# A change to a kernel

A Trainium2 kernel in raw Bass. Each change is traced through the code before it is run; then its result is given, and at the end why.

## The inputs

From the reference program:

~~~python
kernel_name = 'mk_seq_postln_d1_jaxref_r8_b0e0e8'
~~~

The reference program's inputs, by name, type and shape:

~~~text
L0_attn_x: float32 [16, 256, 256]
L0_attn_Wu: float32 [256, 256]
L0_attn_bu: float32 [256]
L0_attn_Wv: float32 [256, 256]
L0_attn_bv: float32 [256]
L0_attn_Wg1: float32 [64, 256]
L0_attn_bg1: float32 [64]
L0_attn_Wg2: float32 [256, 64]
L0_attn_bg2: float32 [256]
L0_attn_conv_w: float32 [256, 1, 3]
L0_attn_conv_b: float32 [256]
L0_ffn_w_gate_up: float32 [2048, 256]
L0_ffn_w_proj: float32 [256, 1024]
~~~

## The kernel

This version passes the check below. Parts that the changes do not touch are left out, as marked.

~~~python
from contextlib import ExitStack
import concourse.bass as bass
from concourse import mybir
ALU = mybir.AluOpType
ACT = mybir.ActivationFunctionType
AX_X = mybir.AxisListType.X
F32 = mybir.dt.float32
F32R = mybir.dt.float32r
BF16 = mybir.dt.bfloat16
F16 = mybir.dt.float16
P = 128
LN_EPS = 1e-5
RMS_EPS = 2.0 ** -23
GROUP = 64
ROUND = 1.5 * 2.0 ** 23
def linear_attention_ternary_ffn(nc, x, Wu, bu, Wv, bv, Wg1, bg1, Wg2, bg2, conv_w, conv_b,
                                 w_gate_up, w_proj, out):
    batches, L, D = x.shape
    R = Wu.shape[0]
    DH = Wg1.shape[0]
    H = w_proj.shape[1]
    UB = 2
    UT = UB * L
    UNITS = batches // UB
    KD, KR, KH = D // P, R // P, H // P
    TT = UT // P
    QP = 4
    QB = KH // QP
    PP = 2
    QCOL = 2 * QB * D
    QG = QCOL // GROUP
    assert UT == 512 and D == 256 and R == D and 2 * DH == P and UNITS % 2 == 0
    assert H == QCOL and PP * P == D
    x_units = x.rearrange("(n b) (t p) d -> n p (b t) d", b=UB, p=P)
    out_units = out.rearrange("(n b) (t p) d -> n p (b t) d", b=UB, p=P)
    with ExitStack() as ctx:
        def sb(name, shape, dt=F32):
            return ctx.enter_context(nc.sbuf_tensor(name, shape, dt))
        def sem(name):
            return ctx.enter_context(nc.semaphore(name))
# ... lines 41 to 43 left out
        minus_half = sb("minus_half", [P, TT])
        restart = sb("restart", [P, KR * UT])
        wu_nat = sb("wu_nat", [P, KR, D])
        wv_nat = sb("wv_nat", [P, KR, D])
        wg1_nat = sb("wg1_nat", [P, D])
        wg2_nat = sb("wg2_nat", [P, KR, 2, DH])
        bu_sb, bv_sb, bg2_sb = (sb(n, [P, KR]) for n in ("bu_sb", "bv_sb", "bg2_sb"))
        bg2_half = sb("bg2_half", [P, KR])
        bg1_sb = sb("bg1_sb", [P, 1])
        cw_sb = sb("cw_sb", [P, KD, 3])
        cw_mid = sb("cw_mid", [P, KD])
        cb_sb = sb("cb_sb", [P, KD])
        wuT_hi, wuT_lo = sb("wuT_hi", [P, KD, R], F32R), sb("wuT_lo", [P, KD, R], F32R)
        wvT_hi, wvT_lo = sb("wvT_hi", [P, KD, R], F32R), sb("wvT_lo", [P, KD, R], F32R)
        wg1T_hi, wg1T_lo = sb("wg1T_hi", [P, KD, P], F32R), sb("wg1T_lo", [P, KD, P], F32R)
        wg2T_hi, wg2T_lo = sb("wg2T_hi", [P, KR, P], F32R), sb("wg2T_lo", [P, KR, P], F32R)
        wgu_nat = sb("wgu_nat", [P, QP, 2 * QB, D])
        wp_nat = sb("wp_nat", [P, PP, H])
        w_bf = sb("w_bf", [P, QP + PP, QCOL], BF16)
        w_t = sb("w_t", [P, QP + PP, QCOL], BF16)
        w_sum = sb("w_sum", [P, QG])
        w_scale = sb("w_scale", [P, QP + PP, QG], BF16)
# ... lines 66 to 91 left out
        SQ = 4
# ... lines 93 to 100 left out
        ps_attn = ctx.enter_context(nc.psum_tensor("ps_attn", [P, 2, UT], F32))
        ps_gu = ctx.enter_context(nc.psum_tensor("ps_gu", [P, 2, 2, UT], F32))
        ps_down = ctx.enter_context(nc.psum_tensor("ps_down", [P, TT, D], F32))
        gu_pairs = [ps_gu[:, 0], ps_gu[:, 1], ps_down[:].rearrange("p (s a) d -> p s (a d)", s=2)]
        ps_ytok = ps_gu[:, 0].rearrange("p a b -> p (a b)").rearrange("p (t d) -> p t d", d=D)
        ps_x1T = ps_attn
        w_pairs = [gu_pairs[n] for n in (1, 2, 2, 0, 1, 0)]
        ps_ss = ps_gu[:, 1, 0, 0:2 * TT].rearrange("p (t e) -> p t e", e=2)
        ident_zero, ident_ready = sem("ident_zero"), sem("ident_ready")
        consts_dve, restart_ready, bias_ready = sem("consts_dve"), sem("restart_ready"), sem("bias_ready")
        x_in = [sem("x_in_even"), sem("x_in_odd")]
        w_small_in, wu_in, wv_in, wg_in, proj_in = (sem(n) for n in ("w_small_in", "wu_in", "wv_in", "wg_in", "proj_in"))
        gu_in = [sem(f"gu_in{q}") for q in range(QP)]
        wa_turned, wa_hi, wa_lo = sem("wa_turned"), sem("wa_hi"), sem("wa_lo")
        w_cast, w_chain, w_ternary, w_scaled, w_diff = (sem(n) for n in ("w_cast", "w_chain", "w_ternary", "w_scaled", "w_diff"))
        w_turned, w_evac = sem("w_turned"), sem("w_evac")
        scale_top, scale_all, alpha_ready = sem("scale_top"), sem("scale_all"), sem("alpha_ready")
        x_turned, x_copied, x_hi, x_lo = sem("x_turned"), sem("x_copied"), sem("x_hi"), sem("x_lo")
        conv_mid, conv_tap = sem("conv_mid"), sem("conv_tap")
        h1_mm, h1_relu, h1_hi, h1_lo = sem("h1_mm"), sem("h1_relu"), sem("h1_hi"), sem("h1_lo")
        gate_mm, gate_tanh, gate_ready = sem("gate_mm"), sem("gate_tanh"), sem("gate_ready")
        u_mm, ug_made, cum_made = sem("u_mm"), sem("ug_made"), sem("cum_made")
        v_mm, vg_made, go_made = sem("v_mm"), sem("vg_made"), sem("go_made")
        go_hi, go_lo_first, go_lo_second = sem("go_hi"), sem("go_lo_first"), sem("go_lo_second")
        uv_mm, y_made, y_turned = sem("uv_mm"), sem("y_made"), sem("y_turned")
        bn1_stats, bn1_mom, bn1_veps = sem("bn1_stats"), sem("bn1_mom"), sem("bn1_veps")
        bn1_rstd, bn1_shift, x1_norm = sem("bn1_rstd"), sem("bn1_shift"), sem("x1_norm")
        x1_turned, x1_hi, x1_lo = sem("x1_turned"), sem("x1_hi"), sem("x1_lo")
        gu_mm, silu_made, h_made, h_hi, h_lo = (sem(n) for n in ("gu_mm", "silu_made", "h_made", "h_hi", "h_lo"))
        sq_made, sq_added, sqs_hi, sqs_lo = sem("sq_made"), sem("sq_added"), sem("sqs_hi"), sem("sqs_lo")
        ss_mm, down_mm, rms_based, rms_ready = sem("ss_mm"), sem("down_mm"), sem("rms_based"), sem("rms_ready")
        z_made, bn2_stats, bn2_mom, bn2_veps = sem("z_made"), sem("bn2_stats"), sem("bn2_mom"), sem("bn2_veps")
        bn2_rstd, bn2_shift, out_norm = sem("bn2_rstd"), sem("bn2_shift"), sem("out_norm")
        out_free = sem("out_free")
        def turned(bank, at):
            return bank[:, at:at + 2 * P].rearrange("p (k r) -> p k r", k=KD)
# ... lines 137 to 139 left out
        def before(k):
            return k - 3 if k >= 3 else max(m for m in range(KH) if m % 3 == k % 3) - KH
        def later(u):
            return not isinstance(u, int) or u > 0
        block = ctx.enter_context(nc.Block())
        @block.sync
        def _(sp):
            def load_x(j, c):
                u = 2 * j + c
                if not isinstance(u, int) or u >= 2:
                    sp.wait_ge(x_turned, u - 1)
                sp.dma_start(x_tok[:, c % 2], x_units[u]).then_inc(x_in[c % 2], 16)
            def store(j, c):
                u = 2 * j + c
                sp.wait_ge(out_norm, TT * (u + 1))
                sp.dma_start(out_units[u], out_tok[:]).then_inc(out_free, 16)
            load_x(0, 0)
            sp.dma_start(wg1_nat[0:DH, :], Wg1).then_inc(wg_in, 16)
            sp.dma_start(wg1_nat[DH:P, :], Wg1).then_inc(wg_in, 16)
            for e in range(2):
                sp.dma_start(wg2_nat[:, :, e], Wg2.rearrange("(c p) h -> p c h", p=P)).then_inc(wg_in, 16)
            rows = w_gate_up.rearrange("(s q b p) d -> q p s b d", s=2, q=QP, p=P)
            for q in range(QP):
                for s in range(2):
                    sp.dma_start(wgu_nat[:, q, s * QB:(s + 1) * QB], rows[q, :, s]).then_inc(gu_in[q], 16)
            load_x(0, 1)
            sp.dma_start(wp_nat[:], w_proj.rearrange("(c p) h -> p c h", p=P)).then_inc(proj_in, 16)
            load_x(1, 0)
            load_x(1, 1)
            with sp.Fori(0, UNITS // 2 - 2) as j:
                for c in range(2):
                    load_x(j, c + 4)
                    store(j, c)
            for u in range(UNITS - 4, UNITS):
                store(0, u)
            sp.wait_ge(out_free, 16 * (UNITS + 1))
        @block.gpsimd
        def _(pool):
            nc.gpsimd.memset(ident[:], 0.0).then_inc(ident_zero, 1)
            nc.gpsimd.memset(ident_bf[:], 0.0).then_inc(ident_zero, 1)
            pool.wait_ge(ident_zero, 2)
            for m in (ident, ident_bf):
                nc.gpsimd.affine_select(out=m[:], in_=m[:], compare_op=ALU.not_equal, fill=1.0, base=0,
                                        pattern=[[-1, P]], channel_multiplier=1).then_inc(ident_ready, 1)
            small = [(bu_sb[:], bu.rearrange("(c p) -> p c", p=P)), (bv_sb[:], bv.rearrange("(c p) -> p c", p=P)),
                     (bg2_sb[:], bg2.rearrange("(c p) -> p c", p=P)), (cb_sb[:], conv_b.rearrange("(c p) -> p c", p=P)),
                     (cw_sb[:], conv_w.rearrange("(c p) o k -> p c (o k)", p=P)),
                     (bg1_sb[0:DH, :], bg1.rearrange("(p o) -> p o", o=1)),
                     (bg1_sb[DH:P, :], bg1.rearrange("(p o) -> p o", o=1))]
            with nc.allow_non_contiguous_dma(reason="a few small vectors, one value per partition"):
                for dst, src in small:
                    pool.dma_start(dst, src).then_inc(w_small_in, 16)
            def finish_weights(q):
                pool.wait_ge(w_ternary, q + 1)
                t = w_t[:, q].rearrange("p (g e) -> p g e", e=GROUP)
                nc.gpsimd.tensor_tensor(t, t, w_scale[:, q].unsqueeze(2).to_broadcast([P, QG, GROUP]),
                                        ALU.mult).then_inc(w_scaled, 1)
                pool.wait_ge(w_scaled, q + 1)
                nc.gpsimd.tensor_tensor(w_t[:, q], w_t[:, q], w_bf[:, q], ALU.subtract).then_inc(w_diff, 1)
            def ln1_root(j, c):
                pool.wait_ge(bn1_veps, 2 * j + c + 1)
                nc.gpsimd.tensor_tensor(rstd1[:], veps1[:], minus_half[:], ALU.pow).then_inc(bn1_rstd, 1)
            def ln2_root(j, c):
                pool.wait_ge(bn2_veps, 2 * j + c + 1)
                nc.gpsimd.tensor_tensor(rstd2[:], veps2[:], minus_half[:], ALU.pow).then_inc(bn2_rstd, 1)
            def rms_root(j, c):
                pool.wait_ge(rms_based, 2 * j + c + 1)
                nc.gpsimd.tensor_tensor(rms_inv[:], rms_base[:], minus_half[:], ALU.pow).then_inc(rms_ready, 1)
            def add_square(j, c, k):
                u = 2 * j + c
                pool.wait_ge(sq_made, KH * u + k + 1)
                if k > 1:
                    pool.wait_ge(sq_added, (KH - 1) * u + k - 1)
                elif later(u):
                    pool.wait_ge(sqs_lo, u)
                first = sq[:, 0] if k == 1 else sq_sum[:]
                nc.gpsimd.tensor_tensor(sq_sum[:], first, sq[:, k % SQ], ALU.add).then_inc(sq_added, 1)
            def split_go(j, c):
                u = 2 * j + c
                pool.wait_ge(go_hi, KR * (u + 1))
                if later(u):
                    pool.wait_ge(uv_mm, KD * u)
                nc.gpsimd.tensor_tensor(goT_lo[:, 1], goT[:, 1], goT_hi[:, 1].bitcast(F32),
                                        ALU.subtract).then_inc(go_lo_second, 1)
            def first_part(j, c):
                if later(2 * j + c):
                    ln2_root(j, c - 1)
                add_square(j, c, 1)
            def second_part(j, c, attn=True):
                add_square(j, c, 2)
                if attn:
                    split_go(j, c + 1)
                add_square(j, c, 3)
                for k in range(4, KH - 1):
                    add_square(j, c, k)
                if attn:
                    ln1_root(j, c + 1)
                add_square(j, c, KH - 1)
                rms_root(j, c)
            pool.wait_ge(consts_dve, 3)
            finish_weights(0)
            finish_weights(1)
            ln1_root(0, 0)
            pool.wait_ge(scale_top, 1)
            nc.gpsimd.partition_all_reduce(top[:, 1:2], top[:, 0:1], P, bass.bass_isa.ReduceOp.max).then_inc(scale_all, 1)
            for q in range(2, QP + PP):
                finish_weights(q)
            first_part(0, 0)
            with pool.Fori(0, UNITS // 2 - 1) as j:
                for c in range(2):
                    second_part(j, c)
                    first_part(j, c + 1)
            second_part(0, UNITS - 2)
            first_part(0, UNITS - 1)
            second_part(0, UNITS - 1, attn=False)
            ln2_root(0, UNITS - 1)
        @block.scalar
        def _(act):
            act.dma_start(wu_nat[:], Wu.rearrange("(c p) d -> p c d", p=P)).then_inc(wu_in, 16)
            act.dma_start(wv_nat[:], Wv.rearrange("(c p) d -> p c d", p=P)).then_inc(wv_in, 16)
            def round_weights(n):
                act.wait_ge(wa_turned, n + 1)
                for dst, src in wa_parts[n]:
                    nc.scalar.activation(dst[0][:], src, ACT.Copy).then_inc(wa_hi, 1)
            def cast_weights(q):
                src = wgu_nat[:, q].rearrange("p b d -> p (b d)") if q < QP else wp_nat[:, q - QP]
                if q < QP:
                    act.wait_ge(gu_in[q], 32)
                else:
                    act.wait_ge(proj_in, 16)
                nc.scalar.activation(w_bf[:, q], src, ACT.Copy).then_inc(w_cast, 1)
            def evacuate_gate_up(q):
                act.wait_ge(w_turned, q + 1)
                for k in range(KD):
                    src = w_pairs[q][:, k].rearrange("p (s m) -> p s m", s=2)
                    dst = wguT[:, k].rearrange("p (s q m) -> p s q m", s=2, q=QP)[:, :, q]
                    nc.scalar.activation(dst, src, ACT.Copy).then_inc(w_evac, 1)
            def evacuate_proj(q):
                act.wait_ge(w_turned, QP + q + 1)
                nc.scalar.activation(wpT[:, :, q * P:(q + 1) * P], w_pairs[QP + q].rearrange("p a (k m) -> p (a k) m", m=P),
                                     ACT.Copy).then_inc(w_evac, 1)
            def copy_x(j, c):
                u = 2 * j + c
                act.wait_ge(x_turned, u + 1)
                if later(u):
                    act.wait_ge(x_lo, u)
                    act.wait_ge(conv_tap, 2 * KD * u)
                nc.scalar.activation(xT[:], ps_attn[:], ACT.Copy).then_inc(x_copied, 1)
            def round_x(j, c):
                u = 2 * j + c
                act.wait_ge(x_copied, u + 1)
                if later(u):
                    act.wait_ge(v_mm, u)
                nc.scalar.activation(xT_hi[:], xT[:], ACT.Copy).then_inc(x_hi, 1)
            def conv_middle(j, c):
                u = 2 * j + c
                if later(u):
                    act.wait_ge(y_made, KD * u)
                else:
                    act.wait_ge(bias_ready, 2)
                for k in range(KD):
                    nc.scalar.activation(convT[:, k], xT[:, k], ACT.Identity, bias=cb_sb[:, k:k + 1],
                                         scale=cw_mid[:, k:k + 1]).then_inc(conv_mid, 1)
            def relu_h1(j, c):
                u = 2 * j + c
                act.wait_ge(h1_mm, u + 1)
                if later(u):
                    act.wait_ge(h1_lo, u)
                nc.scalar.activation(h1[:], ps_attn[:, 0], ACT.Relu, bias=bg1_sb[:, 0:1]).then_inc(h1_relu, 1)
                act.wait_ge(h1_relu, u + 1)
                if later(u):
                    act.wait_ge(gate_mm, u)
                nc.scalar.activation(h1_parts[:], h1[:], ACT.Copy).then_inc(h1_hi, 1)
            def tanh_gates(j, c):
                u = 2 * j + c
                act.wait_ge(gate_mm, u + 1)
                if later(u):
                    act.wait_ge(vg_made, KR * u)
                for m in range(KR):
                    nc.scalar.activation(gateT[:, m], ps_attn[:, m], ACT.Tanh, bias=bg2_half[:, m:m + 1],
                                         scale=0.5).then_inc(gate_tanh, 1)
            def round_go(j, c):
                u = 2 * j + c
                if later(u):
                    act.wait_ge(uv_mm, KD * u)
                for m in range(KR):
                    act.wait_ge(go_made, KR * u + m + 1)
                    nc.scalar.activation(goT_hi[:, m], goT[:, m], ACT.Copy).then_inc(go_hi, 1)
            def normalize1(j, c):
                u = 2 * j + c
                act.wait_ge(bn1_shift, u + 1)
                for t in range(TT):
                    nc.scalar.activation(x1_tok[:, c % 2, t], ps_ytok[:, t], ACT.Identity, bias=shift1[:, t:t + 1],
                                         scale=rstd1[:, t:t + 1]).then_inc(x1_norm, 1)
            def round_x1(j, c):
                u = 2 * j + c
                if later(u):
                    act.wait_ge(gu_mm, KH * u)
                for k in range(KD):
                    act.wait_ge(x1_turned, KD * u + k + 1)
                    nc.scalar.activation(x1T_hi[:, k], ps_x1T[:, k], ACT.Copy).then_inc(x1_hi, 1)
            def silu_gate(j, c, k):
                u = 2 * j + c
                act.wait_ge(gu_mm, KH * u + k + 1)
                if k >= 3 or later(u):
                    act.wait_ge(h_made, KH * u + before(k) + 1)
                nc.scalar.activation(silu[:, k % 3], gu_pairs[k % 3][:, 0], ACT.Silu).then_inc(silu_made, 1)
# ... lines 347 to 357 left out
            def round_square_sum(j, c):
                u = 2 * j + c
                act.wait_ge(sq_added, (KH - 1) * (u + 1))
                nc.scalar.activation(sq_hi[:], sq_sum[:], ACT.Copy).then_inc(sqs_hi, 1)
            def normalize2(j, c):
                u = 2 * j + c
                act.wait_ge(bn2_shift, u + 1)
                act.wait_ge(out_free, 16 * (u + 1))
                for t in range(TT):
                    nc.scalar.activation(out_tok[:, t], z[:, t], ACT.Identity, bias=shift2[:, t:t + 1],
                                         scale=rstd2[:, t:t + 1]).then_inc(out_norm, 1)
            def first_part(j, c, attn=True):
                if attn:
                    relu_h1(j, c + 1)
                silu_gate(j, c, 0)
                silu_gate(j, c, 1)
                if attn:
                    tanh_gates(j, c + 1)
                round_h(j, c, 0)
                silu_gate(j, c, 2)
                round_h(j, c, 1)
                if later(2 * j + c):
                    normalize2(j, c - 1)
            def second_part(j, c, attn=True, ahead=True):
# ... lines 382 to 384 left out
                if attn:
                    round_go(j, c + 1)
                round_h(j, c, 3)
                silu_gate(j, c, 5)
# ... lines 389 to 394 left out
                if ahead:
                    copy_x(j, c + 2)
                    round_x(j, c + 2)
                if attn:
                    normalize1(j, c + 1)
                round_square_sum(j, c)
                if attn:
                    round_x1(j, c + 1)
                if ahead:
                    conv_middle(j, c + 2)
            round_weights(0)
            copy_x(0, 0)
            round_x(0, 0)
            cast_weights(0)
            round_weights(1)
            act.wait_ge(w_small_in, 16 * 7)
            relu_h1(0, 0)
            round_weights(2)
            tanh_gates(0, 0)
            cast_weights(1)
            conv_middle(0, 0)
            cast_weights(2)
            cast_weights(3)
            round_go(0, 0)
            evacuate_gate_up(0)
            copy_x(0, 1)
            evacuate_gate_up(1)
            normalize1(0, 0)
            round_x1(0, 0)
            round_x(0, 1)
            conv_middle(0, 1)
            for q in range(PP):
                cast_weights(QP + q)
            relu_h1(0, 1)
            silu_gate(0, 0, 0)
            silu_gate(0, 0, 1)
            tanh_gates(0, 1)
            evacuate_gate_up(2)
            round_h(0, 0, 0)
# ... lines 434 to 436 left out
            for q in range(PP):
                evacuate_proj(q)
            with act.Fori(0, UNITS // 2 - 1) as j:
                for c in range(2):
                    second_part(j, c)
# ... lines 442 to 447 left out
        def _(dve):
            nc.vector.memset(minus_half[:], -0.5).then_inc(consts_dve, 1)
            nc.vector.memset(ones_h[:], 1.0).then_inc(consts_dve, 1)
            nc.vector.memset(restart[:], 1.0).then_inc(consts_dve, 1)
            dve.wait_ge(consts_dve, 3)
            nc.vector.memset(restart[:].rearrange("p (s l) -> p s l", l=L)[:, :, 0:1], 0.0).then_inc(out_free, 16)
            def split_weights(n):
                dve.wait_ge(wa_hi, (2, 3, 4)[n])
                for dst, src in wa_parts[n]:
                    nc.vector.tensor_tensor(dst[1][:], src, dst[0][:].bitcast(F32), ALU.subtract).then_inc(wa_lo, 1)
            def bias_forms():
                dve.wait_ge(w_small_in, 16 * 7)
                nc.vector.tensor_scalar(cw_mid[:], cw_sb[:, :, 1], 1.0, None, ALU.add).then_inc(bias_ready, 1)
                nc.vector.tensor_scalar(bg2_half[:], bg2_sb[:], 0.5, None, ALU.mult).then_inc(bias_ready, 1)
            chained = [0]
            def link(instruction):
                chained[0] += 1
                instruction.then_inc(w_chain, 1)
                dve.wait_ge(w_chain, chained[0])
            def group_scales(q):
                dve.wait_ge(w_cast, q + 1)
                w = w_bf[:, q].rearrange("p (g e) -> p g e", e=GROUP)
                link(nc.vector.tensor_reduce(w_sum[:], w, AX_X, ALU.add, apply_absolute_value=True))
                link(nc.vector.tensor_scalar(w_scale[:, q], w_sum[:], 1.0 / GROUP, 1e-8, ALU.mult, ALU.max))
                link(nc.vector.reciprocal(w_rscale[:, q], w_scale[:, q]))
            def ternary(q):
                w = w_bf[:, q].rearrange("p (g e) -> p g e", e=GROUP)
                t = w_t[:, q].rearrange("p (g e) -> p g e", e=GROUP)
                link(nc.vector.tensor_tensor(t, w, w_rscale[:, q].unsqueeze(2).to_broadcast([P, QG, GROUP]), ALU.mult))
                link(nc.vector.tensor_scalar(w_t[:, q], w_t[:, q], -1.0, 1.0, ALU.max, ALU.min))
                nc.vector.tensor_scalar(w_t[:, q], w_t[:, q], ROUND, ROUND, ALU.add, ALU.subtract).then_inc(w_ternary, 1)
            def hidden_scale():
                dve.wait_ge(scale_all, 1)
                link(nc.vector.tensor_tensor(top[:, 2:3], top[:, 1:2], top[:, 1:2], ALU.mult))
                link(nc.vector.reciprocal(top[:, 3:4], top[:, 2:3]))
                link(nc.vector.tensor_scalar(alpha[:], top[:, 3:4], 2.0 ** 15 / (2 * D) ** 2, None, ALU.mult))
                link(nc.vector.tensor_tensor(top[:, 2:3], alpha[:], alpha[:], ALU.mult))
                nc.vector.tensor_scalar(alpha_eps[:], top[:, 2:3], RMS_EPS, None, ALU.mult).then_inc(alpha_ready, 1)
                dve.wait_ge(alpha_ready, 1)
            def split_x(j, c):
                u = 2 * j + c
                dve.wait_ge(x_hi, u + 1)
                if later(u):
                    dve.wait_ge(v_mm, u)
                nc.vector.tensor_tensor(xT_lo[:], xT[:], xT_hi[:].bitcast(F32), ALU.subtract).then_inc(x_lo, 1)
            def conv_taps(j, c, tap):
                u = 2 * j + c
                to, of = (slice(1, L), slice(0, L - 1)) if tap == 0 else (slice(0, L - 1), slice(1, L))
                if tap == 0:
                    dve.wait_ge(conv_mid, KD * (u + 1))
                else:
                    dve.wait_ge(conv_tap, KD * (2 * u + 1))
                for k in range(KD):
                    acc = convT[:, k].rearrange("p (b l) -> p b l", b=UB)[:, :, to]
                    src = xT[:, k].rearrange("p (b l) -> p b l", b=UB)[:, :, of]
                    nc.vector.scalar_tensor_tensor(acc, src, cw_sb[:, k, tap:tap + 1], acc, ALU.mult,
                                                   ALU.add).then_inc(conv_tap, 1)
            def split_h1(j, c):
                u = 2 * j + c
                dve.wait_ge(h1_hi, u + 1)
                nc.vector.tensor_tensor(h1_parts[DH:P, :], h1[DH:P, :], h1_parts[DH:P, :].bitcast(F32),
                                        ALU.subtract).then_inc(h1_lo, 1)
            def gates(j, c):
                u = 2 * j + c
                dve.wait_ge(gate_tanh, KR * (u + 1))
                nc.vector.tensor_scalar(gateT[:], gateT[:], 1.0, None, ALU.add).then_inc(gate_ready, 1)
            def gate_u(j, c):
                u = 2 * j + c
                dve.wait_ge(gate_ready, u + 1)
                dve.wait_ge(u_mm, u + 1)
                for m in range(KR):
                    nc.vector.scalar_tensor_tensor(ugT[:, m], ps_attn[:, m], bu_sb[:, m:m + 1], gateT[:, m],
                                                   ALU.add, ALU.mult).then_inc(ug_made, 1)
                dve.wait_ge(ug_made, KR * (u + 1))
                nc.vector.tensor_tensor_scan(cumT[:].rearrange("p m t -> p (m t)"), restart[:],
                                             ugT[:].rearrange("p m t -> p (m t)"), 0.0, ALU.mult,
                                             ALU.add).then_inc(cum_made, 1)
            def gate_v(j, c):
                u = 2 * j + c
                dve.wait_ge(v_mm, u + 1)
                for m in range(KR):
                    nc.vector.scalar_tensor_tensor(vgT[:, m], ps_attn[:, m], bv_sb[:, m:m + 1], gateT[:, m],
                                                   ALU.add, ALU.mult).then_inc(vg_made, 1)
                dve.wait_ge(cum_made, u + 1)
                if later(u):
                    dve.wait_ge(go_lo_second, u)
                for m in range(KR):
                    dve.wait_ge(vg_made, KR * u + m + 1)
                    nc.vector.tensor_tensor(goT[:, m], cumT[:, m], vgT[:, m], ALU.mult).then_inc(go_made, 1)
            def split_go(j, c, whole=False):
                u = 2 * j + c
                dve.wait_ge(go_hi, KR * u + 1)
                if later(u):
                    dve.wait_ge(uv_mm, KD * u)
                nc.vector.tensor_tensor(goT_lo[:, 0], goT[:, 0], goT_hi[:, 0].bitcast(F32),
                                        ALU.subtract).then_inc(go_lo_first, 1)
                if whole:
                    dve.wait_ge(go_hi, KR * u + 2)
                    nc.vector.tensor_tensor(goT_lo[:, 1], goT[:, 1], goT_hi[:, 1].bitcast(F32),
                                            ALU.subtract).then_inc(go_lo_second, 1)
            def add_conv(j, c):
                u = 2 * j + c
                dve.wait_ge(conv_tap, 2 * KD * (u + 1))
                if later(u):
                    dve.wait_ge(y_turned, 2 * u)
                for k in range(KD):
                    dve.wait_ge(uv_mm, KD * u + k + 1)
                    nc.vector.scalar_tensor_tensor(yT[:, k], ps_attn[:, k], 0.25, convT[:, k], ALU.mult,
                                                   ALU.add).then_inc(y_made, 1)
            def moments(stats, mom, veps, mom_made, veps_made, u):
                nc.vector.tensor_tensor(mom[:, 0], stats[:, :, 1], stats[:, :, 4], ALU.add)
                nc.vector.tensor_tensor(mom[:, 1], stats[:, :, 1], stats[:, :, 4], ALU.subtract).then_inc(mom_made, 1)
                nc.vector.scalar_tensor_tensor(mom[:, 2], stats[:, :, 2], D * LN_EPS, stats[:, :, 5], ALU.add, ALU.add)
                dve.wait_ge(mom_made, 2 * u + 1)
# ... lines 562 to 566 left out
            def stats_y(j, c):
                u = 2 * j + c
                if later(u):
                    dve.wait_ge(x1_norm, TT * u)
                for t in range(TT):
                    if t % 2 == 0:
                        dve.wait_ge(y_turned, 2 * u + t // 2 + 1)
                    nc.vector.bn_stats(stats1[:, t], ps_ytok[:, t]).then_inc(bn1_stats, 1)
                dve.wait_ge(bn1_stats, TT * (u + 1))
                moments(stats1, mom1, veps1, bn1_mom, bn1_veps, u)
            def shift_y(j, c):
                dve.wait_ge(bn1_rstd, 2 * j + c + 1)
                nc.vector.scalar_tensor_tensor(shift1[:], mom1[:, 0], -0.5, rstd1[:], ALU.mult,
                                               ALU.mult).then_inc(bn1_shift, 1)
            def split_x1(j, c):
                u = 2 * j + c
                if later(u):
                    dve.wait_ge(gu_mm, KH * u)
                for k in range(KD):
                    dve.wait_ge(x1_hi, KD * u + k + 1)
                    nc.vector.tensor_tensor(x1T_lo[:, k], ps_x1T[:, k], x1T_hi[:, k], ALU.subtract).then_inc(x1_lo, 1)
            def make_h(j, c, k):
                u = 2 * j + c
                dve.wait_ge(silu_made, KH * u + k + 1)
                if k >= 3 or later(u):
                    dve.wait_ge(sq_made, KH * u + before(k) + 1)
                    dve.wait_ge(h_lo, KH * u + before(k) + 1)
                nc.vector.scalar_tensor_tensor(hT[:, k % 3], gu_pairs[k % 3][:, 1], alpha[:, 0:1], silu[:, k % 3],
                                               ALU.mult, ALU.mult).then_inc(h_made, 1)
            def split_h(j, c, k):
                u = 2 * j + c
                dve.wait_ge(h_hi, KH * u + k + 1)
                if k == 0 and later(u):
                    dve.wait_ge(down_mm, TT * u)
                nc.vector.tensor_tensor(hT_lo[:, k], hT[:, k % 3], hT_hi[:, k], ALU.subtract).then_inc(h_lo, 1)
            def split_square_sum(j, c):
                u = 2 * j + c
                dve.wait_ge(sqs_hi, u + 1)
                nc.vector.tensor_tensor(sq_lo[:], sq_sum[:], sq_hi[:], ALU.subtract).then_inc(sqs_lo, 1)
            def rms_under_root(j, c):
                dve.wait_ge(ss_mm, 2 * j + c + 1)
                nc.vector.tensor_scalar(rms_base[:], ps_ss[:, :, 0], 2.0 ** 18 / H, alpha_eps[:, 0:1], ALU.mult,
                                        ALU.add).then_inc(rms_based, 1)
            def add_ffn(j, c):
                u = 2 * j + c
                dve.wait_ge(rms_ready, u + 1)
                dve.wait_ge(down_mm, TT * (u + 1))
                for t in range(TT):
                    nc.vector.scalar_tensor_tensor(z[:, t], ps_down[:, t], rms_inv[:, t:t + 1], x1_tok[:, c % 2, t],
                                                   ALU.mult, ALU.add).then_inc(z_made, 1)
            def stats_z(j, c):
                u = 2 * j + c
                for t in range(TT):
                    dve.wait_ge(z_made, TT * u + t + 1)
                    nc.vector.bn_stats(stats2[:, t], z[:, t]).then_inc(bn2_stats, 1)
                dve.wait_ge(bn2_stats, TT * (u + 1))
                moments(stats2, mom2, veps2, bn2_mom, bn2_veps, u)
            def shift_z(j, c):
                dve.wait_ge(bn2_rstd, 2 * j + c + 1)
                nc.vector.scalar_tensor_tensor(shift2[:], mom2[:, 0], -0.5, rstd2[:], ALU.mult,
                                               ALU.mult).then_inc(bn2_shift, 1)
            def first_part(j, c, attn=True):
                previous = later(2 * j + c)
                if previous:
                    add_ffn(j, c - 1)
                if attn:
                    split_h1(j, c + 1)
                    conv_taps(j, c + 1, 2)
                make_h(j, c, 0)
                if previous:
                    stats_z(j, c - 1)
                make_h(j, c, 1)
                if attn:
                    gates(j, c + 1)
                split_h(j, c, 0)
                if previous:
                    shift_z(j, c - 1)
                make_h(j, c, 2)
                if attn:
                    gate_u(j, c + 1)
                split_h(j, c, 1)
            def second_part(j, c, attn=True, ahead=True):
                split_h(j, c, 2)
                make_h(j, c, 3)
                if attn:
                    gate_v(j, c + 1)
                make_h(j, c, 4)
                if attn:
                    split_go(j, c + 1)
                split_h(j, c, 3)
                make_h(j, c, 5)
                split_h(j, c, 4)
                make_h(j, c, 6)
                split_h(j, c, 5)
                if attn:
                    add_conv(j, c + 1)
                split_h(j, c, 6)
                make_h(j, c, 7)
                if attn:
                    stats_y(j, c + 1)
                split_h(j, c, 7)
                if attn:
                    shift_y(j, c + 1)
                if ahead:
                    split_x(j, c + 2)
                split_square_sum(j, c)
                if attn:
                    split_x1(j, c + 1)
                rms_under_root(j, c)
                if ahead:
                    conv_taps(j, c + 2, 0)
            split_weights(0)
            split_x(0, 0)
            split_weights(1)
            bias_forms()
            group_scales(0)
            split_h1(0, 0)
            split_weights(2)
            ternary(0)
            gates(0, 0)
            conv_taps(0, 0, 0)
            gate_u(0, 0)
            group_scales(1)
            gate_v(0, 0)
            split_go(0, 0, whole=True)
            conv_taps(0, 0, 2)
            ternary(1)
            add_conv(0, 0)
            group_scales(2)
            stats_y(0, 0)
            group_scales(3)
            nc.vector.tensor_reduce(top[:, 0:1], w_scale[:, 0:QP].rearrange("p q g -> p (q g)"), AX_X,
                                    ALU.max).then_inc(scale_top, 1)
            shift_y(0, 0)
            ternary(2)
            split_x1(0, 0)
            split_x(0, 1)
            ternary(3)
            split_h1(0, 1)
            hidden_scale()
            make_h(0, 0, 0)
            conv_taps(0, 1, 0)
            group_scales(4)
            make_h(0, 0, 1)
            gates(0, 1)
            ternary(4)
            make_h(0, 0, 2)
            split_h(0, 0, 0)
            gate_u(0, 1)
            group_scales(5)
            ternary(5)
            conv_taps(0, 1, 2)
            split_h(0, 0, 1)
            with dve.Fori(0, UNITS // 2 - 1) as j:
                for c in range(2):
                    second_part(j, c)
                    first_part(j, c + 1)
            second_part(0, UNITS - 2, ahead=False)
            first_part(0, UNITS - 1, attn=False)
            second_part(0, UNITS - 1, attn=False, ahead=False)
            add_ffn(0, UNITS - 1)
            stats_z(0, UNITS - 1)
            shift_z(0, UNITS - 1)
        @block.tensor
        def _(pe):
            def turn_attn_weights():
                pe.wait_ge(ident_ready, 2)
                pe.wait_ge(wg_in, 64)
                for k in range(KD):
                    nc.tensor.transpose(ps_gu[:, 1, 0, k * P:(k + 1) * P], wg1_nat[:, k * P:(k + 1) * P], ident[:])
                for m in range(KR):
                    last = nc.tensor.transpose(ps_gu[:, 1, 0, (2 + m) * P:(3 + m) * P],
                                               wg2_nat[:, m].rearrange("p e h -> p (e h)"), ident[:])
                last.then_inc(wa_turned, 1)
                turn_x(0, 0)
                for n, (loaded, nat) in enumerate(((wu_in, wu_nat), (wv_in, wv_nat))):
                    pe.wait_ge(loaded, 16)
                    for k in range(KD):
                        for m in range(KR):
                            last = nc.tensor.transpose(ps_gu[:, 0, n, k * R + m * P:k * R + (m + 1) * P],
                                                       nat[:, m, k * P:(k + 1) * P], ident[:])
                    last.then_inc(wa_turned, 1)
            def turn_weights(q):
                pe.wait_ge(w_diff, q + 1)
                for n in range(2 * KD * QB):
                    at = (n % (2 * QB)) * D + n // (2 * QB) * P if q < QP else n * P
                    dst = w_pairs[q].rearrange("p a (n m) -> p (a n) m", m=P)[:, n]
                    nc.tensor.matmul(dst, w_bf[:, q, at:at + P], ident_bf[:], start=True, stop=False)
                    last = nc.tensor.matmul(dst, w_t[:, q, at:at + P], ident_bf[:], start=False, stop=True)
                last.then_inc(w_turned, 1)
            def turn_x(j, c):
                u = 2 * j + c
                pe.wait_ge(x_in[c % 2], 16 * (j + c // 2 + 1))
                if later(u):
                    pe.wait_ge(y_made, KD * u)
                for k in range(KD):
                    for t in range(TT):
                        last = nc.tensor.transpose(ps_attn[:, k, t * P:(t + 1) * P],
                                                   x_tok[:, c % 2, t, k * P:(k + 1) * P], ident[:])
                last.then_inc(x_turned, 1)
            def three_products(dst, w_hi, w_lo, a_hi, a_lo, kk, m):
                n = 0
                for k in range(kk):
                    ws = slice(m * P, (m + 1) * P)
                    for w, a in ((w_hi, a_hi), (w_hi, a_lo), (w_lo, a_hi)):
                        last = nc.tensor.matmul(dst, w[:, k, ws], a[:, k], start=(n == 0), stop=(n == 3 * kk - 1))
                        n += 1
                return last
            def h1_products(j, c):
                u = 2 * j + c
                pe.wait_ge(x_lo, u + 1)
                if later(u):
                    pe.wait_ge(x1_lo, KD * (u - 1) + 1)
                three_products(ps_attn[:, 0], wg1T_hi, wg1T_lo, xT_hi, xT_lo, KD, 0).then_inc(h1_mm, 1)
            def gate_products(j, c):
                u = 2 * j + c
                pe.wait_ge(h1_lo, u + 1)
                for m in range(KR):
                    nc.tensor.matmul(ps_attn[:, m], wg2T_hi[:, m], h1_parts[:], start=True, stop=False)
                    last = nc.tensor.matmul(ps_attn[:, m], wg2T_lo[:, m], h1_parts[:], start=False, stop=True)
                last.then_inc(gate_mm, 1)
            def u_products(j, c):
                u = 2 * j + c
                pe.wait_ge(gate_tanh, KR * (u + 1))
                for m in range(KR):
                    last = three_products(ps_attn[:, m], wuT_hi, wuT_lo, xT_hi, xT_lo, KD, m)
                last.then_inc(u_mm, 1)
            def v_products(j, c):
                u = 2 * j + c
                pe.wait_ge(ug_made, KR * (u + 1))
                for m in range(KR):
                    last = three_products(ps_attn[:, m], wvT_hi, wvT_lo, xT_hi, xT_lo, KD, m)
                last.then_inc(v_mm, 1)
# ... lines 800 to 816 left out
            def turn_x1(j, c, ahead=True):
                u = 2 * j + c
                if ahead:
                    pe.wait_ge(x_copied, u + 2)
                pe.wait_ge(x1_norm, TT * (u + 1))
                for k in range(KD):
                    for t in range(TT):
                        last = nc.tensor.transpose(ps_x1T[:, k, t * P:(t + 1) * P],
                                                   x1_tok[:, c % 2, t, k * P:(k + 1) * P], ident[:])
                    last.then_inc(x1_turned, 1)
# ... lines 827 to 844 left out
            def down_block(t, k):
                nc.tensor.matmul(ps_down[:, t], hT_hi[:, k, t * P:(t + 1) * P], wpT[:, k], start=(k == 0), stop=False)
                return nc.tensor.matmul(ps_down[:, t], hT_lo[:, k, t * P:(t + 1) * P], wpT[:, k],
                                        start=False, stop=(k == KH - 1))
            def down_first_tiles(j, c):
# ... lines 850 to 859 left out
            def down(t):
                for k in range(KH):
                    last = down_block(t, k)
                last.then_inc(down_mm, 1)
            def square_sums(j, c):
                u = 2 * j + c
                pe.wait_ge(sqs_lo, u + 1)
                for t in range(TT):
                    nc.tensor.matmul(ps_ss[:, t, 0:1], sq_hi[:, t * P:(t + 1) * P], ones_h[:, 0:1], start=True, stop=False)
                    last = nc.tensor.matmul(ps_ss[:, t, 0:1], sq_lo[:, t * P:(t + 1) * P], ones_h[:, 0:1],
                                            start=False, stop=True)
                last.then_inc(ss_mm, 1)
            def first_part(j, c, attn=True):
                if attn:
                    h1_products(j, c + 1)
                gate_up(j, c, 0)
                gate_up(j, c, 1)
                if attn:
                    gate_products(j, c + 1)
                gate_up(j, c, 2)
                if attn:
                    u_products(j, c + 1)
            def second_part(j, c, attn=True, ahead=True):
# ... lines 883 to 891 left out
                    turn_y(j, c + 1)
                if ahead:
                    turn_x(j, c + 2)
                down_first_tiles(j, c)
                down(1)
                if attn:
                    turn_x1(j, c + 1, ahead)
                square_sums(j, c)
                down(3)
            turn_attn_weights()
            pe.wait_ge(wa_lo, 2)
            h1_products(0, 0)
            gate_products(0, 0)
            pe.wait_ge(wa_lo, 3)
            u_products(0, 0)
            pe.wait_ge(wa_lo, 4)
            v_products(0, 0)
            turn_weights(0)
            uv_products(0, 0)
            turn_y(0, 0)
            turn_x(0, 1)
            turn_weights(1)
            turn_x1(0, 0)
# ... lines 915 to 930 left out
            pe.wait_ge(consts_dve, 3)
            with pe.Fori(0, UNITS // 2 - 1) as j:
                for c in range(2):
                    second_part(j, c)
# ... lines 935 to 938 left out
_INS = ['L0_attn_x', 'L0_attn_Wu', 'L0_attn_bu', 'L0_attn_Wv', 'L0_attn_bv', 'L0_attn_Wg1', 'L0_attn_bg1',
        'L0_attn_Wg2', 'L0_attn_bg2', 'L0_attn_conv_w', 'L0_attn_conv_b', 'L0_ffn_w_gate_up', 'L0_ffn_w_proj']
def kernel(**inputs):
# ... lines 942 to 947 left out
    for name in _INS:
        a = _np.ascontiguousarray(inputs[name])
        arrays[f"in_{name}"] = a
        args.append(nc.dram_tensor(f"in_{name}", a.shape, _mybir.dt.from_np(a.dtype), kind="ExternalInput").ap())
    shape = inputs["L0_attn_x"].shape
    out = nc.dram_tensor("out_0_dram", shape, _mybir.dt.float32, kind="ExternalOutput").ap()
# ... lines 954 to 957 left out
~~~

## The check

Each version is built for the chip and then run in the instruction-level simulator with its race detector on. The run must end, and the outputs must be finite and agree with the reference within bounds. A version can fail by a data race, a semaphore race, a deadlock, NaN or inf, wrong values, a read of memory that it has not written, or a refusal by the build. The simulator fills memory that was never written with NaN and refuses most reads of bytes that still belong to an earlier tile. The race detector takes semaphore waits and drains, with what follows from them, as order. Queue order serves between TensorE's matmuls and transposes, except in the row-tile case below; on another engine it does not order a compute instruction's write after an earlier compute instruction's read, whatever the distance. It also counts as data races, when nothing orders them, two engines on one PSUM bank and 32-partition quadrant, reads included; two matmuls from different row tiles of one tiling mode into one bank and quadrant; and two Pool instructions in which different Q7 cores both read or both write the same 16 partitions, the cores being counted from each operand's start partition. A wait on an engine's compute instruction covers its earlier compute instructions. Most reads of SBUF or PSUM bytes last written under another tensor's name are refused, padding included.

## Change 1, to the kernel above

~~~diff
--- before.py
+++ after.py
@@ -50,6 +50,7 @@
         bu_sb, bv_sb, bg2_sb = (sb(n, [P, KR]) for n in ("bu_sb", "bv_sb", "bg2_sb"))
         bg2_half = sb("bg2_half", [P, KR])
         bg1_sb = sb("bg1_sb", [P, 1])
+        warm = sb("warm", [P, 1])
         cw_sb = sb("cw_sb", [P, KD, 3])
         cw_mid = sb("cw_mid", [P, KD])
         cb_sb = sb("cb_sb", [P, KD])
@@ -109,6 +110,7 @@
         ident_zero, ident_ready = sem("ident_zero"), sem("ident_ready")
         consts_dve, restart_ready, bias_ready = sem("consts_dve"), sem("restart_ready"), sem("bias_ready")
         x_in = [sem("x_in_even"), sem("x_in_odd")]
+        bg1_in, table_warm = sem("bg1_in"), sem("table_warm")
         w_small_in, wu_in, wv_in, wg_in, proj_in = (sem(n) for n in ("w_small_in", "wu_in", "wv_in", "wg_in", "proj_in"))
         gu_in = [sem(f"gu_in{q}") for q in range(QP)]
         wa_turned, wa_hi, wa_lo = sem("wa_turned"), sem("wa_hi"), sem("wa_lo")
@@ -154,10 +156,6 @@
                 sp.wait_ge(out_norm, TT * (u + 1))
                 sp.dma_start(out_units[u], out_tok[:]).then_inc(out_free, 16)
             load_x(0, 0)
-            sp.dma_start(wg1_nat[0:DH, :], Wg1).then_inc(wg_in, 16)
-            sp.dma_start(wg1_nat[DH:P, :], Wg1).then_inc(wg_in, 16)
-            for e in range(2):
-                sp.dma_start(wg2_nat[:, :, e], Wg2.rearrange("(c p) h -> p c h", p=P)).then_inc(wg_in, 16)
             rows = w_gate_up.rearrange("(s q b p) d -> q p s b d", s=2, q=QP, p=P)
             for q in range(QP):
                 for s in range(2):
@@ -181,21 +179,18 @@
             for m in (ident, ident_bf):
                 nc.gpsimd.affine_select(out=m[:], in_=m[:], compare_op=ALU.not_equal, fill=1.0, base=0,
                                         pattern=[[-1, P]], channel_multiplier=1).then_inc(ident_ready, 1)
-            small = [(bu_sb[:], bu.rearrange("(c p) -> p c", p=P)), (bv_sb[:], bv.rearrange("(c p) -> p c", p=P)),
-                     (bg2_sb[:], bg2.rearrange("(c p) -> p c", p=P)), (cb_sb[:], conv_b.rearrange("(c p) -> p c", p=P)),
+            small = [(bg2_sb[:], bg2.rearrange("(c p) -> p c", p=P)), (bu_sb[:], bu.rearrange("(c p) -> p c", p=P)),
+                     (cb_sb[:], conv_b.rearrange("(c p) -> p c", p=P)),
                      (cw_sb[:], conv_w.rearrange("(c p) o k -> p c (o k)", p=P)),
-                     (bg1_sb[0:DH, :], bg1.rearrange("(p o) -> p o", o=1)),
-                     (bg1_sb[DH:P, :], bg1.rearrange("(p o) -> p o", o=1))]
+                     (bv_sb[:], bv.rearrange("(c p) -> p c", p=P))]
             with nc.allow_non_contiguous_dma(reason="a few small vectors, one value per partition"):
                 for dst, src in small:
                     pool.dma_start(dst, src).then_inc(w_small_in, 16)
-            def finish_weights(q):
+            def scale_ternary(q):
                 pool.wait_ge(w_ternary, q + 1)
                 t = w_t[:, q].rearrange("p (g e) -> p g e", e=GROUP)
                 nc.gpsimd.tensor_tensor(t, t, w_scale[:, q].unsqueeze(2).to_broadcast([P, QG, GROUP]),
                                         ALU.mult).then_inc(w_scaled, 1)
-                pool.wait_ge(w_scaled, q + 1)
-                nc.gpsimd.tensor_tensor(w_t[:, q], w_t[:, q], w_bf[:, q], ALU.subtract).then_inc(w_diff, 1)
             def ln1_root(j, c):
                 pool.wait_ge(bn1_veps, 2 * j + c + 1)
                 nc.gpsimd.tensor_tensor(rstd1[:], veps1[:], minus_half[:], ALU.pow).then_inc(bn1_rstd, 1)
@@ -237,13 +232,13 @@
                 add_square(j, c, KH - 1)
                 rms_root(j, c)
             pool.wait_ge(consts_dve, 3)
-            finish_weights(0)
-            finish_weights(1)
+            scale_ternary(0)
+            scale_ternary(1)
             ln1_root(0, 0)
             pool.wait_ge(scale_top, 1)
             nc.gpsimd.partition_all_reduce(top[:, 1:2], top[:, 0:1], P, bass.bass_isa.ReduceOp.max).then_inc(scale_all, 1)
             for q in range(2, QP + PP):
-                finish_weights(q)
+                scale_ternary(q)
             first_part(0, 0)
             with pool.Fori(0, UNITS // 2 - 1) as j:
                 for c in range(2):
@@ -255,8 +250,16 @@
             ln2_root(0, UNITS - 1)
         @block.scalar
         def _(act):
+            act.dma_start(wg1_nat[0:DH, :], Wg1).then_inc(wg_in, 16)
+            act.dma_start(wg1_nat[DH:P, :], Wg1).then_inc(wg_in, 16)
+            for e in range(2):
+                act.dma_start(wg2_nat[:, :, e], Wg2.rearrange("(c p) h -> p c h", p=P)).then_inc(wg_in, 16)
+            with nc.allow_non_contiguous_dma(reason="a small vector, one value per partition"):
+                for half in (bg1_sb[0:DH, :], bg1_sb[DH:P, :]):
+                    act.dma_start(half, bg1.rearrange("(p o) -> p o", o=1)).then_inc(bg1_in, 16)
             act.dma_start(wu_nat[:], Wu.rearrange("(c p) d -> p c d", p=P)).then_inc(wu_in, 16)
             act.dma_start(wv_nat[:], Wv.rearrange("(c p) d -> p c d", p=P)).then_inc(wv_in, 16)
+            nc.scalar.activation(warm[:], nc.const_aps.tensor(0.0, (P, 1), F32), ACT.Silu).then_inc(table_warm, 1)
             def round_weights(n):
                 act.wait_ge(wa_turned, n + 1)
                 for dst, src in wa_parts[n]:
@@ -402,26 +405,27 @@
                     round_x1(j, c + 1)
                 if ahead:
                     conv_middle(j, c + 2)
-            round_weights(0)
             copy_x(0, 0)
             round_x(0, 0)
+            round_weights(0)
+            round_weights(1)
             cast_weights(0)
-            round_weights(1)
-            act.wait_ge(w_small_in, 16 * 7)
+            act.wait_ge(bg1_in, 32)
             relu_h1(0, 0)
             round_weights(2)
+            act.wait_ge(bias_ready, 2)
             tanh_gates(0, 0)
             cast_weights(1)
             conv_middle(0, 0)
             cast_weights(2)
+            round_go(0, 0)
             cast_weights(3)
-            round_go(0, 0)
             evacuate_gate_up(0)
             copy_x(0, 1)
+            round_x(0, 1)
+            normalize1(0, 0)
             evacuate_gate_up(1)
-            normalize1(0, 0)
             round_x1(0, 0)
-            round_x(0, 1)
             conv_middle(0, 1)
             for q in range(PP):
                 cast_weights(QP + q)
@@ -456,7 +460,7 @@
                 for dst, src in wa_parts[n]:
                     nc.vector.tensor_tensor(dst[1][:], src, dst[0][:].bitcast(F32), ALU.subtract).then_inc(wa_lo, 1)
             def bias_forms():
-                dve.wait_ge(w_small_in, 16 * 7)
+                dve.wait_ge(w_small_in, 16 * 5)
                 nc.vector.tensor_scalar(cw_mid[:], cw_sb[:, :, 1], 1.0, None, ALU.add).then_inc(bias_ready, 1)
                 nc.vector.tensor_scalar(bg2_half[:], bg2_sb[:], 0.5, None, ALU.mult).then_inc(bias_ready, 1)
             chained = [0]
@@ -476,6 +480,9 @@
                 link(nc.vector.tensor_tensor(t, w, w_rscale[:, q].unsqueeze(2).to_broadcast([P, QG, GROUP]), ALU.mult))
                 link(nc.vector.tensor_scalar(w_t[:, q], w_t[:, q], -1.0, 1.0, ALU.max, ALU.min))
                 nc.vector.tensor_scalar(w_t[:, q], w_t[:, q], ROUND, ROUND, ALU.add, ALU.subtract).then_inc(w_ternary, 1)
+            def difference(q):
+                dve.wait_ge(w_scaled, q + 1)
+                nc.vector.tensor_tensor(w_t[:, q], w_t[:, q], w_bf[:, q], ALU.subtract).then_inc(w_diff, 1)
             def hidden_scale():
                 dve.wait_ge(scale_all, 1)
                 link(nc.vector.tensor_tensor(top[:, 2:3], top[:, 1:2], top[:, 1:2], ALU.mult))
@@ -675,46 +682,52 @@
                 rms_under_root(j, c)
                 if ahead:
                     conv_taps(j, c + 2, 0)
+            split_x(0, 0)
             split_weights(0)
-            split_x(0, 0)
             split_weights(1)
-            bias_forms()
             group_scales(0)
             split_h1(0, 0)
+            bias_forms()
+            ternary(0)
             split_weights(2)
-            ternary(0)
             gates(0, 0)
+            group_scales(1)
+            difference(0)
             conv_taps(0, 0, 0)
             gate_u(0, 0)
-            group_scales(1)
+            ternary(1)
             gate_v(0, 0)
             split_go(0, 0, whole=True)
             conv_taps(0, 0, 2)
-            ternary(1)
+            difference(1)
+            group_scales(2)
             add_conv(0, 0)
-            group_scales(2)
             stats_y(0, 0)
+            ternary(2)
+            shift_y(0, 0)
             group_scales(3)
             nc.vector.tensor_reduce(top[:, 0:1], w_scale[:, 0:QP].rearrange("p q g -> p (q g)"), AX_X,
                                     ALU.max).then_inc(scale_top, 1)
-            shift_y(0, 0)
-            ternary(2)
+            split_x(0, 1)
+            difference(2)
             split_x1(0, 0)
-            split_x(0, 1)
             ternary(3)
             split_h1(0, 1)
             hidden_scale()
+            group_scales(4)
             make_h(0, 0, 0)
-            conv_taps(0, 1, 0)
-            group_scales(4)
+            difference(3)
+            ternary(4)
             make_h(0, 0, 1)
             gates(0, 1)
-            ternary(4)
-            make_h(0, 0, 2)
-            split_h(0, 0, 0)
-            gate_u(0, 1)
             group_scales(5)
             ternary(5)
+            difference(4)
+            make_h(0, 0, 2)
+            gate_u(0, 1)
+            difference(5)
+            split_h(0, 0, 0)
+            conv_taps(0, 1, 0)
             conv_taps(0, 1, 2)
             split_h(0, 0, 1)
             with dve.Fori(0, UNITS // 2 - 1) as j:
@@ -730,7 +743,6 @@
         @block.tensor
         def _(pe):
             def turn_attn_weights():
-                pe.wait_ge(ident_ready, 2)
                 pe.wait_ge(wg_in, 64)
                 for k in range(KD):
                     nc.tensor.transpose(ps_gu[:, 1, 0, k * P:(k + 1) * P], wg1_nat[:, k * P:(k + 1) * P], ident[:])
@@ -738,7 +750,6 @@
                     last = nc.tensor.transpose(ps_gu[:, 1, 0, (2 + m) * P:(3 + m) * P],
                                                wg2_nat[:, m].rearrange("p e h -> p (e h)"), ident[:])
                 last.then_inc(wa_turned, 1)
-                turn_x(0, 0)
                 for n, (loaded, nat) in enumerate(((wu_in, wu_nat), (wv_in, wv_nat))):
                     pe.wait_ge(loaded, 16)
                     for k in range(KD):
@@ -898,6 +909,8 @@
                     turn_x1(j, c + 1, ahead)
                 square_sums(j, c)
                 down(3)
+            pe.wait_ge(ident_ready, 2)
+            turn_x(0, 0)
             turn_attn_weights()
             pe.wait_ge(wa_lo, 2)
             h1_products(0, 0)
~~~

### Trace

1. The hunks, in order.
 - Adds the SBUF tensor `warm` [P, 1].
 - Adds semaphores `bg1_in` and `table_warm`.
 - SP loses the four `wg_in` DMAs.
 - Pool: the small list goes from 7 to 5 DMAs on `w_small_in`; `finish_weights` becomes `scale_ternary`, without the subtract.
 - ACT: gains the `wg_in` DMAs, two `bg1_in` DMAs and a Silu into `warm`.
 - ACT prologue: reordered; `w_small_in` wait replaced by `bg1_in` 32 and `bias_ready` 2.
 - DVE: `bias_forms` waits 80; new `difference(q)` takes the `w_t` subtract and `w_diff`; prologue reordered.
 - PE: the `ident_ready` wait and `turn_x(0, 0)` move ahead of `turn_attn_weights`.

2. `warm` is 4 bytes a partition, written only by the new ACT instruction and never read. Its input is the builder's constant 0.0. Does anything write that before the read? The passing `silu_gate` gives no bias and no scale, and the printed code does not define how the constant is filled; that belongs to the builder. Operands are SBUF fp32 on ScalarE, a legal pairing. `table_warm` has no waiter, so no wait can be confused by it.

3. DMA counts. `wg_in`: 2 + 2 DMAs, 64, matching `pe.wait_ge(wg_in, 64)`. `bg1_in`: two DMAs, 32, matching the full total. `w_small_in`: five entries, 80, matching `16 * 5`. All waits are for totals, so no partial count passes early.

4. Who still reads the small vectors after the ACT wait is gone? `bg1_sb` is read in `relu_h1`, behind `bg1_in` 32. `bg2_half` is read in `tanh_gates`, behind `bias_ready` 2. `cb_sb` and `cw_mid` are read in `conv_middle(0, 0)`, behind the same wait; DVE raised it after `w_small_in` 80, so the `cb_sb` DMA is covered. `bu_sb`, `bv_sb`, `cw_sb` are read on DVE in `gate_u`, `gate_v`, `conv_taps`, all after `bias_forms` on that queue. Every reader has its order.

5. PE start: `ident_ready` 2, `turn_x(0, 0)` into `ps_attn`, then the weights. ACT matches: `copy_x`, `round_x`, `round_weights(0)` (`wa_turned` 1), `round_weights(1)` (2). DVE `split_x(0, 0)` waits `x_hi` 1, then `split_weights(0)` waits `wa_hi` 2. `h1_products` waits `wa_lo` 2 and `x_lo` 1. `relu_h1` gives `h1_hi`; DVE `group_scales(0)` needs `w_cast` 1, which precedes `relu_h1` on ACT. No cycle. Banks: the wg transposes are in `ps_gu[:, 1, 0]`, and DVE reads after both ACT reads by `wa_hi` 2; wu and wv are in separate banks, split behind counts 3 and 4.

6. Next, q = 0. `ternary(0)` raises `w_ternary` 1, Pool scales and raises `w_scaled` 1, `difference(0)` waits for it, subtracts in place, raises `w_diff` 1. Pool does not touch `w_t[:, 0]` again, and DVE's own earlier ternary write is ordered through Pool's wait. `w_bf` was already awaited by `w_cast`. PE's `turn_weights(0)` waits `w_diff` 1. `tanh_gates(0, 0)` waits `gate_mm` 1, which needs `h1_lo`, done before `bias_forms`. `gates`, `group_scales(1)` (`w_cast` 2, after `tanh_gates` on ACT), `gate_u` (`u_mm`, PE having `wa_lo` 3), `gate_v` (`wa_lo` 4 from `split_weights(2)`) all advance.

7. `split_go(0, 0, whole=True)` waits `go_hi` 1, 2; ACT reaches `round_go` after `cast_weights(2)`. `difference(1)` needs `w_scaled` 2, with `ternary(1)` above it. `group_scales(2)` needs `w_cast` 3, ahead of `round_go`. `add_conv`, `stats_y`, `ternary(2)`, `shift_y`: the last needs `bn1_rstd` from Pool after `scale_ternary(1)`. Satisfied.

8. ACT: `copy_x(0, 1)` needs `x_turned` 2, `x_lo` 1 and `conv_tap` 4; DVE has done both taps. Does the earlier `round_x(0, 1)` overwrite `xT_hi` too soon? It waits `v_mm` 1, covering PE's reads; the DVE read is covered by `x_lo` 1. `split_x(0, 1)` waits `x_hi` 2 and `v_mm` 1, so `xT_lo` is guarded too.

9. q = 2: `difference(2)` needs `w_scaled` 3. Pool first waits `scale_top`, which DVE raises before `difference(2)`. No cycle. `split_x1` needs `x1_hi`, from `turn_x1(0, 0)`, which needs `x1_norm` 4 and `x_copied` 2; both are issued without `w_diff` 3.

10. q = 3: `difference(3)` now stands after `split_h1(0, 1)` and `make_h(0, 0, 0)`. Could PE want `w_diff` 4 before those? `w_pairs[3]` is `gu_pairs[0]`, also the bank pair of `gate_up(0, 0, 0)`. On ACT no evacuation of q = 3 is printed before `silu_gate(0, 0, 0)`; the only gap is after `round_h(0, 0, 0)`. Turning q = 3 ahead of that gate_up would already block the old version, so `gate_up(0, 0, 0)` precedes it. Closed.

11. q = 4 and 5: the old `ternary(4)` already stood after `gates(0, 1)`, and the old `ternary(5)` after `make_h(0, 0, 2)` and `gate_u(0, 1)`. The new `difference(4)` follows `gates(0, 1)` but precedes `make_h(0, 0, 2)`; `difference(5)` follows `make_h` 2 and `gate_u`. Neither waits on later work than before. `group_scales(4)` and `(5)` need `w_cast` 5, 6, which ACT gives before `relu_h1(0, 1)`.

12. `conv_taps(0, 1, 0)` later: waits `conv_mid` 4; the second tap waits `conv_tap` 2 * 3 = 6 = 4 + 2. `split_h(0, 0, 0)` later holds up only `h_lo`, whose printed DVE waiters begin at `make_h` k = 3.

13. ACT now runs `normalize1(0, 0)` before `evacuate_gate_up(1)`. PE formerly had evacuation 1 implied by `x1_norm` 4. `turn_weights(2)` overwrites the same `ps_down`; whether it has its own `w_evac` wait lies in the unprinted lines 915 to 930. Partly left out too: down_first_tiles, gate_up, kernel, moments, round_h, second_part, turn_y, uv_products. The `w_evac` increments keep their order, so any such count keeps its meaning; `w_evac` exists for just this purpose.

14. Weighing: no cycle, no uncovered read, no changed arithmetic; the subtract merely changes engine, between legal bf16 SBUF operands. The riskiest new access is DVE's in-place write of `w_t[:, q]` after Pool's, closed by `dve.wait_ge(w_scaled, q + 1)`. The residue is step 13's hidden wait. The expected result is a pass.

Verdict before the run: it passes the check (chance of passing: 82 in 100).

### Result

The version passed the check.

## Why change 1 passed

A near version failed with a data race:

~~~text
RaceCondition: Single-core race (core 0)
READ(bg2_half) without proper synchronization with prior op WRITE(bg2_half) which is DVE instruction #14, but this READ is only synchronized with DVE instructions through #12.
Prior Instruction I-912 : DVE TensorScalarPtr out=[dt.float32@bg2_half_set:[[2, 128], [1, 2]]] in=[dt.float32@bg2_sb_set:[[2, 128], [1, 2]], 0.5] op0=AluOpType.mult reverse0=False op1=AluOpType.bypass reverse1=False apply_transpose=False is_tensor_scalar_addr=False is_scalar_tensor_tensor=False is_tensor_tensor_scan=False negate_second_output=False  update:S[bias_ready]++1
[cut]
~~~

From that version to this one:

~~~diff
--- before.py
+++ after.py
@@ -414,5 +414,5 @@
             relu_h1(0, 0)
             round_weights(2)
-            act.wait_ge(w_small_in, 16 * 5)
+            act.wait_ge(bias_ready, 2)
             tanh_gates(0, 0)
             cast_weights(1)
~~~

The change lets ACT wait at `relu_h1(0, 0)` for `bg1_sb` alone instead of all the small vectors and moves DVE's `bias_forms()` later, behind `split_h1(0, 0)`. The place that could most easily break is `tanh_gates(0, 0)`: it reads `bg2_half` as its bias, and that tensor is not loaded by DMA but computed by the second instruction of `bias_forms`. `act.wait_ge(bias_ready, 2)` just before it holds: `bias_ready` has two increments, the second on the `bg2_half` write, so 2 covers both `cw_mid` and `bg2_half`. Through DVE's own `dve.wait_ge(w_small_in, 16 * 5)` it also covers the DMA of `cb_sb`.

The near version had `act.wait_ge(w_small_in, 16 * 5)` there. That covers only the DMAs. Its message names the read of `bg2_half` against the DVE write that updates `bias_ready`, DVE instruction #14, with the reader synchronized only through #12; the two missing are likely the two `bias_forms` instructions. `tanh_gates` waits on `gate_mm`, which leads back to DVE no later than `split_h1`, now issued before `bias_forms`. In the old order `bias_forms()` stood before `split_h1(0, 0)`, so `gate_mm` covered it, as a wait on an engine's compute instruction covers its earlier compute instructions. The rule comes from the check and the message.

The trace in hindsight. The forecast was right. Step 4 decided it: it names `bg2_half`, its reader `tanh_gates` and the `bias_ready` 2 wait, and step 6 has `h1_lo` done before `bias_forms`, which is why the wait is needed. Steps 10 and 13 rested on left-out lines of the PE and ACT prologues; step 2 left the builder's constant open. The result settles these for the simulator: the run ended without a race, so the moved evacuation and the constant operand are ordered there. Nothing is settled for a chip, not run.

To carry over. When a producer's instructions move later on their own queue, or a broad DMA wait is narrowed, check each consumer of a value computed from the loaded data: waits or drains, with what follows from them, must order it after the computing instruction, for example a wait on that instruction or on a later compute instruction of that engine, directly or through another engine, since a wait on the DMA or on an earlier instruction of that engine alone does not cover it.
